# A change to a kernel

A Trainium2 kernel in raw Bass. Each change is traced through the code before it is run; then its result is given, and at the end why.

## The inputs

From the reference program:

~~~python
kernel_name = 'mk_flamingo_gated_d1_seqx_r4_1289a8'
~~~

The reference program's inputs, by name, type and shape:

~~~text
x: float32 [32, 128, 256]
ctx_1024: float32 [32, 128, 256]
g_xattn: float32 [1]
g_ffn: float32 [1]
L0_xattn_w: float32 [1, 1, 256]
L0_xattn_u: float32 [1, 1, 256]
L0_ffn_clip_x: float32 [1]
L0_ffn_clip_down: float32 [1]
L0_ffn_w_gate: float32 [704, 256]
L0_ffn_w_up: float32 [704, 256]
L0_ffn_w_down: float32 [256, 704]
~~~

## The kernel

This version passes the check below. Parts that the changes do not touch are left out, as marked.

~~~python
from contextlib import ExitStack
import concourse.bass as bass
from concourse import mybir
ALU = mybir.AluOpType
ACT = mybir.ActivationFunctionType
AX = mybir.AxisListType
F32 = mybir.dt.float32
BF16 = mybir.dt.bfloat16
I8 = mybir.dt.int8
P = 128
QMAX = 127.0
EPS = 1e-5
def wait(engine, semaphore, value):
    if isinstance(value, int) and value <= 0:
        return
    engine.wait_ge(semaphore, value)
def gated_rwkv_ffn(nc, x, ctx_kv, g_xattn, g_ffn, w, u, clip_x, clip_down, w_gate, w_up, w_down, out):
    SEQS, T, C = x.shape
    I = w_gate.shape[0]
    CH = C // P
    GS = 4
    GROUPS = SEQS // GS
    UNIT = GS * T
    GC = GS * C
    TOK = SEQS * T
    KI = I // P
    IR = I - KI * P
    KA = KI + 1
    BT = 1024
    BLOCKS = TOK // BT
    HB = KI * BT + BT // 2
    CK = 8
    CHUNKS = C // CK
    PAIRS = CHUNKS // 2
    CG = C // P
    LAGS = 2 * T - 1
    SLOTS = 6
    BANKS = 6
    HALF = CK * SEQS
    assert T == P and IR == P // 2 and UNIT == 512 and CH == 2 and 2 * HALF == 512 and CG == 2
    with ExitStack() as stack:
        def sb(name, shape, dt=F32):
            return stack.enter_context(nc.sbuf_tensor(name, shape, dt))
        def sem(name):
# ... lines 45 to 51 stand in the diff
        w_scale = sb("w_scale", [P, 2, KA])
        ident = sb("ident", [P, P])
        ident_b = sb("ident_b", [P, P], BF16)
# ... lines 55 to 67 stand in the diff
        w_intb = sb("w_intb", [P, WC], BF16)
        ekp = hidden[:, 0:2 * SEQS * C]
        ek, pk = [ekp.rearrange("p (c q b) -> p q c b", q=2, b=SEQS)[:, q, :, :] for q in range(2)]
        at = 2 * SEQS * C
        ring = [hidden[:, at + i * GC:at + (i + 1) * GC] for i in range(SLOTS)]
# ... lines 73 to 92 stand in the diff
        silu_even = [silu_out[:, 0, :], h8_space[:, 0:BT]]
        up_even = [up_out[:, :], h8_space[:, BT:2 * BT]]
# ... lines 95 to 102 stand in the diff
            before = 0 if b == 0 else KA + 2 * (b - 1)
            return before + (k + 1 if b == 0 else 1 + k // (KA // 2))
        EVEN = (KA + 1) // 2
        ODD = KA // 2
        SUMS = TOK // (2 * T)
        dve_sums = [n for n in range(SUMS) if n >= SUMS - 8 and n % 4 >= 2]
        pool_sums = [n for n in range(SUMS) if n not in dve_sums]
        def turned(g):
            return ps[:, 2 * (g % 3):2 * (g % 3) + 2, :].rearrange("p a n -> p (a n)")
        def group(tile, g):
            return tile[:, :, g * GS:(g + 1) * GS]
        names = ["g_x", "g_f", "clx", "cld", "tanh_x", "tanh_f", "sgx", "sgd", "s_x", "inv_x", "s_h", "inv_h",
                 "top", "out_scale"]
        S = {n: small[:, i:i + 1] for i, n in enumerate(names)}
# ... lines 117 to 119 left out
        top_all = small[:, 28:29]
        w_inv = sb("w_inv", [P, 2, KA])
        down_diag = sb("down_diag", [P, CH, P])
        mix_scale = sb("mix_scale", [P, 2, KA])
        bn1 = sb("bn1", [P, GS, 6])
        mv1 = sb("mv1", [P, SEQS, 2])
        ve1 = sb("ve1", [P, GS])
# ... lines 127 to 138 stand in the diff
            "ones_set", "ident_set", "flip_set", "lags_set", "lag_done", "lag_stored",
            "tanh_done", "clips_done", "prep",
# ... lines 141 to 149 stand in the diff
        ring_in = [sem(f"ring_in{i}") for i in range(SLOTS)]
        weights_in = s["gate_in"], s["up_in"], s["down_in"]
        block = stack.enter_context(nc.Block())
        x_v = x.rearrange("b t c -> t b c")
        ctx_v = ctx_kv.rearrange("b t c -> t b c")
# ... lines 155 to 162 stand in the diff
                sp.dma_start(S[name], src.rearrange("(a b) -> a b", a=1).broadcast_to([P, 1])) \
                    .then_inc(s[name + "_in"], 16)
            def load_ctx(g):
                if g >= SLOTS:
                    sp.wait_ge(s["ctx_back"], g - SLOTS + 1)
                sp.dma_start(ring[g % SLOTS].rearrange("p (b c) -> p b c", c=C),
                             ctx_v[:, g * GS:(g + 1) * GS, :]).then_inc(ring_in[g % SLOTS], 16)
            def load_x(g):
                sp.dma_start(seqs(x_all, g * GS, GS), x_v[:, g * GS:(g + 1) * GS, :]).then_inc(x_in[g], 16)
            def load_lags(j):
# ... lines 173 to 175 left out
                else:
                    sp.wait_ge(s["ab_done"], before - GROUPS + 1)
                src = bass.AP(lag_dram, j * CK * LAGS, [[1, P], [LAGS, CK], [1, T]])
                sp.dma_start(lag_tile(j), src).then_inc(ring_in[(GROUPS + j) % SLOTS], 16)
# ... lines 180 to 222 left out
        def _(pool):
# ... lines 224 to 228 left out
            for i, value in enumerate((-0.5, EPS, -1.0)):
                nc.gpsimd.memset(consts[:, i, :], value).then_inc(s["ones_set"], 1)
# ... lines 231 to 234 left out
            nc.gpsimd.tensor_copy(ident_b[:, :], ident[:, :]).then_inc(s["ident_set"], 1)
# ... lines 236 to 238 left out
            def rstd1(g):
                pool.wait_ge(s["mv1_done"], g + 1)
                mean, var = mv1[:, g * GS:(g + 1) * GS, 0], mv1[:, g * GS:(g + 1) * GS, 1]
                nr, mr = nr1[:, g * GS:(g + 1) * GS], mr1[:, g * GS:(g + 1) * GS]
                nc.gpsimd.tensor_tensor(ve1[:, :], var, consts[:, 1, :], ALU.add).then_inc(s["ve1_done"], 1)
                pool.wait_ge(s["ve1_done"], g + 1)
                nc.gpsimd.tensor_tensor(rs1[:, :], ve1[:, :], consts[:, 0, :], ALU.pow).then_inc(s["rs1_done"], 1)
# ... lines 246 to 289 stand in the diff
                nc.gpsimd.tensor_tensor(xs, xs, ffn[n // 4 % 2][:, n % 4, :], ALU.add).then_inc(s["sum_done"], 1)
        @block.scalar
        def _(act):
            act.wait_ge(s["g_x_in"], 16)
            nc.scalar.activation(S["tanh_x"], S["g_x"], ACT.Tanh).then_inc(s["tanh_done"], 1)
            nc.scalar.preload_act_table_set("natural_log_exp_and_others")
            def lag_weights():
# ... lines 297 to 303 left out
                nc.scalar.activation(lag_w[:, :, T - 1], wu[:, CG:2 * CG], ACT.Exp).then_inc(s["lag_done"], 1)
                act.wait_ge(s["lag_done"], CG + 1)
                act.dma_start(lag_dram[:, :], lag_w.rearrange("p i j -> p (i j)")).then_inc(s["lag_stored"], 16)
            def exp_k(g):
                act.wait_ge(s["ctx_back"], g + 1)
                nc.scalar.activation(group(ek, g), turned(g).rearrange("p (b c) -> p c b", c=C), ACT.Exp).then_inc(s["ek_done"], 1)
            def exp_z(g):
                if g in DVE_Z:
                    act.wait_ge(s["z1_done"], DVE_Z.index(g) + 1)
                    nc.scalar.activation(ez[:, :, g * GS:(g + 1) * GS],
                                         z1[:, DVE_Z.index(g) % 2, :].rearrange("p (b c) -> p c b", c=C),
                                         ACT.Exp).then_inc(s["ez_done"], 1)
                    return
                act.wait_ge(s["sc1_done"], g + 1)
                xs = seqs(x_all[:, :], g * GS, GS)
                for i in range(GS):
                    n = g * GS + i
# ... lines 321 to 345 stand in the diff
                for i in range(parts):
                    last = nc.scalar.activation(w_int[:, i * cols:(i + 1) * cols], w_nat[m][:, i * cols:(i + 1) * cols],
                                                ACT.Copy, scale=inverse[:, i:i + 1])
                last.then_inc(s["w_quant"], 1)
            def cast_weights(m):
                act.wait_ge(s["w_quant"], m + 1)
                wait(act, s["w_turned"], m)
                nc.scalar.activation(w_intb[:, :], w_int[:, :], ACT.Copy).then_inc(s["w_cast"], 1)
            def keep_weights(m):
                act.wait_ge(s["w_turned"], m + 1)
                banks = ps[:, TURN:TURN + 2, 0:KA * P // 2].bitcast(BF16)
                dst = (wgT[:, :, :], wuT[:, :, :], wdT[:, :, :].rearrange("p k (h n) -> p h k n", n=P))[m]
                if m == 2:
                    banks = banks.rearrange("p h (k n) -> p h k n", n=P)
                nc.scalar.activation(dst, banks, ACT.Copy).then_inc(s["w_stored"], 1)
            def exp_clips():
                act.wait_ge(s["clx_in"], 16)
                nc.scalar.activation(S["sgx"], S["clx"], ACT.Exp, scale=-1.0).then_inc(s["clips_done"], 1)
                act.wait_ge(s["cld_in"], 16)
                nc.scalar.activation(S["sgd"], S["cld"], ACT.Exp, scale=-1.0).then_inc(s["clips_done"], 1)
            def tanh_ffn():
                nc.scalar.preload_act_table(ACT.Silu)
                act.wait_ge(s["g_f_in"], 16)
                nc.scalar.activation(S["tanh_f"], S["g_f"], ACT.Tanh).then_inc(s["tanh_done"], 1)
            lag_weights()
            AHEAD = 5
            for g in range(GROUPS + AHEAD):
                if g < GROUPS:
                    exp_z(g)
# ... lines 375 to 382 stand in the diff
                if m == 8:
                    keep_weights(0)
                    quantise_weights(1)
                    cast_weights(1)
                if m == 11:
                    keep_weights(1)
                    quantise_weights(2)
                    cast_weights(2)
                if m == 14:
# ... lines 392 to 413 stand in the diff
                    act.wait_ge(s["gate_done"], KA * b + k + 1)
                    if b == 0 and k == 0:
                        act.wait_ge(s["scale_x"], 1)
                    even = EVEN * b + k // 2
                    if k % 2 == 0:
                        wait(act, s["h_even"], even - 1)
                    else:
                        wait(act, s["h_odd"], ODD * (b + 1) + k // 2)
                    nc.scalar.activation(silu_out[:, 1, 0:cols] if k % 2 else silu_even[even % 2], banks[0],
                                         ACT.Silu, scale=mix_scale[:, 0, k:k + 1]).then_inc(s["silu_done"], 1)
                    if k % 2 == 0:
# ... lines 425 to 430 stand in the diff
                    if k == 0:
                        wait(act, s["down_done"], 4 * (b - 1))
                    cols = slice(k * BT, min(end * BT, HB))
                    nc.scalar.activation(hq[:, b % 2, cols], h8[:, b % 2, cols], ACT.Copy).then_inc(s["hq_done"], 1)
        @block.vector
        def _(dve):
            prep = [0]
            def link(ins):
                prep[0] += 1
                ins.then_inc(s["prep"], 1)
                dve.wait_ge(s["prep"], prep[0])
            def product(g):
                dve.wait_ge(s["ek_done"], g + 1)
                nc.vector.tensor_tensor(group(pk, g), group(ek, g), turned(g).rearrange("p (b c) -> p c b", c=C),
                                        ALU.mult).then_inc(s["pk_done"], 1)
            def weight_scales(m):
                dve.wait_ge(weights_in[m], 48 if m < 2 else 32)
                rows = w_nat[m].rearrange("p (k c) -> p k c", c=C if m < 2 else KA * P)
                scale, inverse = (w_scale[:, m, :], w_inv[:, m, :]) if m < 2 else (down_scale, down_inv)
                link(nc.vector.tensor_reduce(scale, rows, AX.X, ALU.max, apply_absolute_value=True))
                link(nc.vector.tensor_scalar(scale, scale, 1.0 / QMAX, None, ALU.mult))
                nc.vector.reciprocal(inverse, scale).then_inc(s["w_rec"], 1)
            def stats1(g):
                dve.wait_ge(x_in[g], 16)
                wait(dve, s["mv1_done"], g)
                xs = seqs(x_all[:, :], g * GS, GS)
                for i in range(GS):
                    last = nc.vector.bn_stats(bn1[:, i, :], xs[:, i, :])
                last.then_inc(s["bn1_done"], 1)
                dve.wait_ge(s["bn1_done"], g + 1)
                for i in range(GS):
                    last = nc.vector.bn_aggr(mv1[:, g * GS + i, :], bn1[:, i, :])
                last.then_inc(s["mv1_done"], 1)
            def normalise1(g):
                i = DVE_Z.index(g)
                dve.wait_ge(s["sc1_done"], g + 1)
                wait(dve, s["ez_done"], DVE_Z[i - 2] + 1 if i >= 2 else 0)
                for k in range(GS):
                    n = g * GS + k
# ... lines 470 to 513 stand in the diff
                    link(nc.vector.tensor_scalar(S[n], S[n], 1.0, None, ALU.add))
                    link(nc.vector.reciprocal(S[n], S[n]))
            def down_diagonals():
                for h in range(CH):
                    link(nc.vector.tensor_scalar(down_diag[:, h, :], ident[:, :], down_scale[:, h:h + 1], None,
                                                 ALU.mult))
            for g in range(GROUPS):
                stats1(g)
                if g - 1 in DVE_Z:
# ... lines 523 to 539 stand in the diff
                    weight_scales(1)
                if m == 9:
# ... lines 542 to 560 stand in the diff
                dve.wait_ge(s[prefix + "T"], 1)
# ... lines 562 to 576 stand in the diff
                cols = BT if k < KI else BT // 2
                dve.wait_ge(s["silu_done"], KA * b + k + 3)
                dve.wait_ge(s["up_done"], KA * b + k + 1)
                nc.vector.scalar_tensor_tensor(
                    hidden[:, bass.ds(b * HB + k * BT, cols)],
                    ps[:, 6:8, :].rearrange("p a n -> p (a n)")[:, 0:cols],
                    mix_scale[:, 1, k:k + 1], silu_out[:, 1, 0:cols], ALU.mult, ALU.mult).then_inc(s["h_odd"], 1)
            def peak(b, k):
                cols = BT if k < KI else BT // 2
                if k % 2:
                    dve.wait_ge(s["h_odd"], ODD * (b + 1) + k // 2 + 1)
                else:
# ... lines 589 to 599 stand in the diff
                peak(b, 1)
                multiply(b, 3)
                peak(b, 3)
# ... lines 603 to 612 stand in the diff
            def quantise_h(b):
                for k, end in pieces(b):
                    if k == 0:
                        wait(dve, s["hq_done"], piece(b - 2, KA - 1) if b >= 2 else 0)
                    last = min(end * BT, HB)
                    nc.vector.tensor_scalar(h8[:, b % 2, k * BT:last], hidden[:, b * HB + k * BT:b * HB + last],
                                            S["inv_h"], None, ALU.mult).then_inc(s["h8_done"], 1)
            quantise_h(0)
            dve.wait_ge(s["tanh_done"], 2)
            link(nc.vector.tensor_tensor(S["out_scale"], S["s_h"], S["tanh_f"], ALU.mult))
# ... lines 623 to 626 left out
            for b in range(BLOCKS):
                if b + 2 < BLOCKS:
                    quantise_h(b + 2)
                for i in range(4):
# ... lines 631 to 633 left out
                    nc.vector.tensor_tensor(ffn[b % 2][:, i, :].rearrange("p (j c) -> p j c", c=C),
                                            ps[:, 4 * (b % 2) + i, :].rearrange("p (j c) -> p j c", c=C),
                                            down_row[:, :, :], ALU.mult).then_inc(s["ffn_done"], 1)
                for n in [n for n in dve_sums if n // 4 == b]:
                    dve.wait_ge(s["ffn_done"], n + 1)
                    xs = x_all[:, n * 2 * C:(n + 1) * 2 * C]
                    nc.vector.tensor_tensor(xs, xs, ffn[b % 2][:, n % 4, :], ALU.add).then_inc(s["dve_sum_done"], 1)
        @block.tensor
        def _(pe):
            def reverse(g):
                pe.wait_ge(ring_in[g % SLOTS], 16 * (g // SLOTS + 1))
                wait(pe, s["pk_done"], g - 2)
                for i in range(2):
                    half = slice(i * GC // 2, (i + 1) * GC // 2)
                    last = nc.tensor.matmul(turned(g)[:, half], flip[:, :], ring[g % SLOTS][:, half], start=True, stop=True)
                last.then_inc(s["ctx_back"], 1)
            def accumulate(j):
                n = GROUPS + j
# ... lines 652 to 658 stand in the diff
                                            ekp[:, (j * CK + c) * 2 * SEQS:(j * CK + end) * 2 * SEQS], start=True, stop=True)
                last.then_inc(s["ab_done"], 1)
            def turn_weights(m):
                pe.wait_ge(s["w_cast"], m + 1)
                wait(pe, s["w_stored"], m)
                for h in range(CH):
                    bank = ps[:, TURN + h, 0:KA * P // 2].bitcast(BF16)
                    for k in range(KA):
# ... lines 667 to 684 stand in the diff
            for j in range(CHUNKS):
# ... lines 686 to 693 stand in the diff
                                    ident[:, :]).then_inc(s[prefix + "T"], 1)
# ... lines 695 to 703 stand in the diff
                        elif k % 2 == 0:
                            pe.wait_ge(s["up_kept"], EVEN * (b + 1) + k // 2)
# ... lines 706 to 725 stand in the diff
                last = nc.tensor.matmul(ps[:, 6, h * P:(h + 1) * P], ones[:, :], down_diag[:, h, :], start=True, stop=True)
            last.then_inc(s["row_ps"], 1)
            def down(b, sl):
                for first, end in pieces(b):
                    pe.wait_ge(s["hq_done"], piece(b, first))
                    for i in range(4):
                        if first == 0:
                            wait(pe, s["ffn_done"], 4 * (b - 2) + i + 1)
                        for k in range(first, end):
                            for j in range(2):
# ... lines 736 to 738 left out
                                else:
                                    rows_ = slice(IR, P) if t * P >= BT // 2 else slice(0, IR)
                                    col = KI * BT + t * P % (BT // 2)
                                    lhs, rhs = hq[rows_, sl, col:col + P], wdT[rows_, KI, :]
                                last = nc.tensor.matmul(ps[:, 4 * sl + i, j * C:(j + 1) * C], lhs, rhs,
# ... lines 744 to 766 left out
~~~

## The check

Each version is built for the chip and then run in the instruction-level simulator with its race detector on. The run must end, and the outputs must be finite and agree with the reference within bounds. A version can fail by a data race, a semaphore race, a deadlock, NaN or inf, wrong values, a read of memory that it has not written, or a refusal by the build. The simulator fills memory that was never written with NaN and refuses most reads of bytes that still belong to an earlier tile. The race detector takes semaphore waits and drains, with what follows from them, as order. Queue order serves between TensorE's matmuls and transposes, except in the row-tile case below; on another engine it does not order a compute instruction's write after an earlier compute instruction's read, whatever the distance. It also counts as data races, when nothing orders them, two engines on one PSUM bank and 32-partition quadrant, reads included; two matmuls from different row tiles of one tiling mode into one bank and quadrant; and two Pool instructions in which different Q7 cores both read or both write the same 16 partitions, the cores being counted from each operand's start partition. A wait on an engine's compute instruction covers its earlier compute instructions. Most reads of SBUF or PSUM bytes last written under another tensor's name are refused, padding included.

## Change 1, to the kernel above

~~~diff
--- before.py
+++ after.py
@@ -45,7 +45,7 @@
             return stack.enter_context(nc.semaphore(name))
         x_all = sb("x_all", [P, SEQS * C])
         z_t = sb("z_t", [P, CH, TOK])
-        xq = sb("xq", [P, 2, 2, CH, 512], BF16)
+        early = sb("early", [P, 4 * UNIT])
         wgT = sb("wgT", [P, CH, KA * P], BF16)
         wuT = sb("wuT", [P, CH, KA * P], BF16)
         wdT = sb("wdT", [P, KA, C], BF16)
@@ -55,13 +55,12 @@
         ones = sb("ones", [P, P])
         flip = sb("flip", [P, P])
         small = sb("small", [P, 64])
-        peaks = sb("peaks", [P, GROUPS])
         h_peaks = sb("h_peaks", [P, BLOCKS * KA])
         down_row = sb("down_row", [P, 2, C])
         silu_out = sb("silu_out", [P, 2, BT])
         up_out = sb("up_out", [P, BT])
         hidden = sb("hidden", [P, BLOCKS * HB])
-        x8 = sb("x8", [P, 2, CH, 512], I8)
+        lows = sb("lows", [P, UNIT])
         h8_space = sb("h8_space", [P, 2 * HB // 4])
         WC = KA * C
         w_int = sb("w_int", [P, WC], I8)
@@ -73,20 +72,23 @@
         assert at + SLOTS * GC <= BLOCKS * HB and CK * T == GC
         def lag_tile(j):
             return ring[(GROUPS + j) % SLOTS].rearrange("p (g t) -> p g t", t=T)
-        z_all = hidden[:, 0:SEQS * C]
         z_flat = z_t[:, :, :].rearrange("p h n -> p (h n)")
         ez = z_flat.rearrange("p (c b) -> p c b", b=SEQS)
         late = silu_out[:, :, :].rearrange("p s n -> p (s n)")
         den = h8_space[:, WC:WC + 2 * 512].rearrange("p (s n) -> p s n", s=2)
         rden = late[:, 0:2 * 512].rearrange("p (s n) -> p s n", s=2)
-        mixed = late[:, 2 * 512:4 * 512].rearrange("p (s c b) -> p s c b", s=2, b=SEQS)
+        num = late[:, 2 * 512:4 * 512].rearrange("p (s n) -> p s n", s=2)
         lnd = up_out[:, 0:512]
         DVE_Z = 0, 2, 4, 6
         z1 = late[:, 0:2 * GC].rearrange("p (s n) -> p s n", s=2)
         lag_w = up_out[:, 512:512 + CG * LAGS].rearrange("p (i j) -> p i j", i=CG)
         lag_row = down_row[:, :, :].rearrange("p j c -> p (j c)")[:, 0:LAGS]
-        xq_flat = xq[:, :, :, :, :].rearrange("p a b c d -> p (a b c d)").bitcast(F32)
-        w_nat = [xq_flat[:, 0:WC], h8_space[:, 0:WC], xq_flat[:, 0:WC]]
+        w_nat = [early[:, 0:WC], h8_space[:, 0:WC], early[:, 0:WC]]
+        highs = early[:, 3 * UNIT:4 * UNIT]
+        q8 = z_flat[:, TOK:TOK + TOK // 2].bitcast(I8)
+        QB = 4
+        qb = [z_flat[:, TOK + TOK // 2 + i * UNIT:TOK + TOK // 2 + (i + 1) * UNIT].bitcast(BF16) for i in range(QB)]
+        qT = z_flat[:, 0:TOK].bitcast(BF16).rearrange("p (h n) -> p h n", h=CH)
         hq = z_flat[:, 0:HB].bitcast(BF16).rearrange("p (s n) -> p s n", s=2)
         ffn = [tile.rearrange("p (s n) -> p s n", s=4) for tile in (z_flat[:, HB:HB + 4 * 512], late)]
         h8 = h8_space[:, :].bitcast(I8).rearrange("p (s n) -> p s n", s=2)
@@ -95,8 +97,16 @@
         lag_dram = nc.dram_tensor("lag_w", [P, CG * LAGS], F32, kind="Internal")
         ps = stack.enter_context(nc.psum_tensor("ps", [P, 8, 512], F32))
         TURN = 6
-        def z_bank(g):
-            return (2, 6, 0)[g % 3]
+        def turned_q(g):
+            return ps[:, 5 + 2 * (g % 2), :].bitcast(BF16).rearrange("p (h n) -> p h n", h=CH)
+        def pair_banks(m, q):
+            first = 2 * m % BANKS
+            banks = ps[:, first:first + 2, :].rearrange("p k n -> p (k n)")
+            return banks.rearrange("p (c q b) -> p q c b", q=2, b=SEQS)[:, q, :, :]
+        def by_sequence(tile, m):
+            return tile[:, m % 2, :].rearrange("p (c b) -> p b c", b=SEQS)
+        def pair_x(m):
+            return x_all[:, :].rearrange("p (b c) -> p b c", c=C)[:, :, 2 * m * CK:2 * (m + 1) * CK]
         def pieces(b):
             return [(k, k + 1) for k in range(KA)] if b == 0 else [(0, KA // 2), (KA // 2, KA)]
         def piece(b, k):
@@ -127,12 +137,15 @@
         rs1 = sb("rs1", [P, GS])
         nr1 = sb("nr1", [P, SEQS])
         mr1 = sb("mr1", [P, SEQS])
-        bn2 = sb("bn2", [P, SEQS, 2, 6])
-        mv2 = sb("mv2", [P, SEQS, 2])
-        ve2 = sb("ve2", [P, GS])
-        rs2 = sb("rs2", [P, SEQS])
-        nr2 = sb("nr2", [P, SEQS])
-        mr2 = sb("mr2", [P, SEQS])
+        PARTS = 3
+        part_pairs = [0, 8, 13, PAIRS]
+        bn2 = sb("bn2", [P, SEQS, 2 * PARTS, 3])
+        early_n = sb("early_n", [P, 4])
+        late_n = sb("late_n", [P, 3])
+        row = {n: sb("row_" + n, [P, SEQS])[:, :] for n in ("mean", "rs", "a", "b")}
+        for i, n in enumerate(("sum", "m2", "ln", "sq", "var", "hi", "lo", "peak")):
+            row[n] = up_out[:, 512 + i * SEQS:512 + (i + 1) * SEQS]
+        wide = up_out[:, 768:1024].rearrange("p (i n) -> p i n", i=2)
         consts = sb("consts", [P, 3, GS])
         s = {n: sem(n) for n in (
             "gate_in", "up_in", "down_in", "g_x_in", "g_f_in", "clx_in", "cld_in", "w_in", "u_in",
@@ -141,9 +154,9 @@
             "w_rec", "w_quant", "w_cast", "w_turned", "w_stored",
             "ctx_back", "ek_done", "pk_done", "ab_done", "den_done", "ln_done", "rden_done", "mix_done", "x1_done",
             "bn1_done", "mv1_done", "ve1_done", "rs1_done", "sc1_done", "z1_done", "ez_done",
-            "bn2_done", "mv2_done", "ve2_done", "rs2_done", "sc2_done", "z_done", "z_last", "zT", "z_kept", "peak_done",
+            "x1_last", "extremes_done", "num_done", "counts_set", "m2_done", "ln2_done", "rs2_done", "q8_done", "qb_done", "qT_done", "q_kept",
             "top_done", "topT",
-            "scale_x", "x8_done", "xq_done", "gate_done", "up_done", "silu_done", "up_kept", "h_even", "h_odd",
+            "scale_x", "gate_done", "up_done", "silu_done", "up_kept", "h_even", "h_odd",
             "hpeak_done", "h_top_done", "h_topT", "row_ps",
             "h8_done", "hq_done", "down_done", "ffn_done", "sum_done", "dve_sum_done", "out_done")}
         x_in = [sem(f"x_in{g}") for g in range(GROUPS)]
@@ -155,8 +168,6 @@
         out_v = out.rearrange("b t c -> t b c")
         def seqs(tile, first, n):
             return tile[:, first * C:(first + n) * C].rearrange("p (b c) -> p b c", c=C)
-        def half_bank(j, q):
-            return ps[:, j % BANKS, :].rearrange("p (c q b) -> p q c b", q=2, b=SEQS)[:, q, :, :]
         @block.sync
         def _(sp):
             def load_values(name, src):
@@ -246,44 +257,34 @@
                 pool.wait_ge(s["rs1_done"], g + 1)
                 nc.gpsimd.tensor_tensor(nr, rs1[:, :], consts[:, 2, :], ALU.mult)
                 nc.gpsimd.tensor_tensor(mr, rs1[:, :], mean, ALU.mult).then_inc(s["sc1_done"], 1)
-            def rstd2(g):
-                pool.wait_ge(s["mv2_done"], g + 1)
-                mean, var = mv2[:, g * GS:(g + 1) * GS, 0], mv2[:, g * GS:(g + 1) * GS, 1]
-                rs, nr, mr = [t[:, g * GS:(g + 1) * GS] for t in (rs2, nr2, mr2)]
-                nc.gpsimd.tensor_tensor(ve2[:, :], var, consts[:, 1, :], ALU.add).then_inc(s["ve2_done"], 1)
-                pool.wait_ge(s["ve2_done"], g + 1)
-                nc.gpsimd.tensor_tensor(rs, ve2[:, :], consts[:, 0, :], ALU.pow).then_inc(s["rs2_done"], 1)
-                pool.wait_ge(s["rs2_done"], 2 * g + 1)
-                nc.gpsimd.tensor_tensor(nr, rs, consts[:, 2, :], ALU.mult).then_inc(s["rs2_done"], 1)
-                pool.wait_ge(s["rs2_done"], 2 * g + 2)
-                nc.gpsimd.tensor_tensor(mr, nr, mean, ALU.mult).then_inc(s["sc2_done"], 1)
+            for i, n in enumerate((8 * CK, 8 * CK, 5 * CK, 5 * CK)):
+                nc.gpsimd.memset(early_n[:, i:i + 1], float(n))
+            for i, n in enumerate((26 * CK, 3 * CK, 3 * CK)):
+                last = nc.gpsimd.memset(late_n[:, i:i + 1], float(n))
+            last.then_inc(s["counts_set"], 1)
             def residual(m):
-                pool.wait_ge(s["mix_done"], 2 * m + 2)
-                xs = x_all[:, :].rearrange("p (b c) -> p b c", c=C)[:, :, 2 * m * CK:2 * (m + 1) * CK]
-                nc.gpsimd.tensor_tensor(xs, xs, mixed[:, m % 2, :, :].rearrange("p c b -> p b c"),
-                                        ALU.add).then_inc(s["x1_done"], 1)
+                pool.wait_ge(s["num_done"], m + 1)
+                pool.wait_ge(s["rden_done"], m + 1)
+                nc.gpsimd.tensor_tensor(num[:, m % 2, :], num[:, m % 2, :], rden[:, m % 2, :], ALU.mult).then_inc(s["mix_done"], 1)
+                pool.wait_ge(s["mix_done"], m + 1)
+                nc.gpsimd.tensor_tensor(pair_x(m), pair_x(m), by_sequence(num, m), ALU.add).then_inc(s["x1_done"], 1)
             for g in range(GROUPS):
                 rstd1(g)
-            for m in range(PAIRS):
+            for m in range(PAIRS - 1):
                 residual(m)
-            def normalise_last(g):
-                n = g * GS + GS - 1
-                pool.wait_ge(s["sc2_done"], g + 1)
-                nc.gpsimd.tensor_scalar(z_all[:, n * C:(n + 1) * C], x_all[:, n * C:(n + 1) * C], rs2[:, n:n + 1],
-                                        mr2[:, n:n + 1], ALU.mult, ALU.add).then_inc(s["z_last"], 1)
-            rstd2(0)
-            for g in range(GROUPS):
-                if g + 1 < GROUPS:
-                    rstd2(g + 1)
-                normalise_last(g)
-            with pool.Fori(0, BLOCKS // 2) as pair:
-                b = 2 * pair
-                for i in range(2 * EVEN):
-                    half, k = i // EVEN, 2 * (i % EVEN)
-                    pool.wait_ge(s["silu_done"], KA * (b + half) + k + 3)
-                    pool.wait_ge(s["up_kept"], EVEN * (b + 1) + i + 1)
-                    nc.gpsimd.tensor_tensor(hidden[:, bass.ds((b + half) * HB + k * BT, BT)], silu_even[i % 2],
-                                            up_even[i % 2], ALU.mult).then_inc(s["h_even"], 1)
+            def cast_q(g):
+                pool.wait_ge(s["q8_done"], g + 1)
+                wait(pool, s["qT_done"], g - QB + 1)
+                nc.gpsimd.tensor_copy(qb[g % QB], q8[:, g * GC:(g + 1) * GC]).then_inc(s["qb_done"], 1)
+            for b in range(BLOCKS):
+                for i in range(EVEN):
+                    k, even = 2 * i, EVEN * b + i
+                    pool.wait_ge(s["silu_done"], KA * b + k + 3)
+                    pool.wait_ge(s["up_kept"], even + EVEN + 1)
+                    nc.gpsimd.tensor_tensor(hidden[:, b * HB + k * BT:b * HB + (k + 1) * BT], silu_even[even % 2],
+                                            up_even[even % 2], ALU.mult).then_inc(s["h_even"], 1)
+                    if i < 2 and b + 1 < BLOCKS:
+                        cast_q(2 * (b + 1) + i)
             for n in pool_sums:
                 pool.wait_ge(s["ffn_done"], n + 1)
                 xs = x_all[:, n * 2 * C:(n + 1) * 2 * C]
@@ -321,25 +322,30 @@
                     last = nc.scalar.activation(ez[:, :, n], xs[:, i, :], ACT.Exp,
                                                 scale=nr1[:, n:n + 1], bias=mr1[:, n:n + 1])
                 last.then_inc(s["ez_done"], 1)
+            def numerator(m):
+                act.wait_ge(s["den_done"], m + 1)
+                wait(act, s["x1_done"], m - 1)
+                nc.scalar.activation(num[:, m % 2, :].rearrange("p (c b) -> p c b", b=SEQS), pair_banks(m, 1), ACT.Copy,
+                                     scale=S["tanh_x"]).then_inc(s["num_done"], 1)
             def reciprocal(m):
-                act.wait_ge(s["den_done"], 2 * m + 2)
+                act.wait_ge(s["den_done"], m + 1)
                 wait(act, s["rden_done"], m)
                 nc.scalar.activation(lnd, den[:, m % 2, :], ACT.Ln).then_inc(s["ln_done"], 1)
                 act.wait_ge(s["ln_done"], m + 1)
-                wait(act, s["mix_done"], 2 * m - 2)
+                wait(act, s["mix_done"], m - 1)
                 nc.scalar.activation(rden[:, m % 2, :], lnd, ACT.Exp, scale=-1.0).then_inc(s["rden_done"], 1)
-            def normalise(g):
-                act.wait_ge(s["sc2_done"], g + 1)
-                xs = seqs(x_all[:, :], g * GS, GS)
-                for i in range(GS - 1):
-                    n = g * GS + i
-                    last = nc.scalar.activation(z_all[:, n * C:(n + 1) * C], xs[:, i, :], ACT.Identity,
-                                                scale=rs2[:, n:n + 1], bias=mr2[:, n:n + 1])
-                last.then_inc(s["z_done"], 1)
-            def keep_z(g):
-                act.wait_ge(s["zT"], g + 1)
-                nc.scalar.activation(z_t[:, :, g * UNIT:(g + 1) * UNIT], ps[:, z_bank(g):z_bank(g) + 2, :],
-                                     ACT.Copy).then_inc(s["z_kept"], 1)
+            def rstd2():
+                act.wait_ge(s["m2_done"], 1)
+                nc.scalar.activation(row["ln"], row["m2"], ACT.Ln, bias=consts[:, 1, 0:1],
+                                     scale=1.0 / C).then_inc(s["ln2_done"], 1)
+                act.wait_ge(s["ln2_done"], 1)
+                nc.scalar.activation(row["rs"], row["ln"], ACT.Exp, scale=-0.5).then_inc(s["rs2_done"], 1)
+            def cast_first(g):
+                act.wait_ge(s["q8_done"], g + 1)
+                nc.scalar.activation(qb[g % QB], q8[:, g * GC:(g + 1) * GC], ACT.Copy).then_inc(s["qb_done"], 1)
+            def keep_q(g):
+                act.wait_ge(s["qT_done"], g + 1)
+                nc.scalar.activation(qT[:, :, g * UNIT:(g + 1) * UNIT], turned_q(g), ACT.Copy).then_inc(s["q_kept"], 1)
             def quantise_weights(m):
                 act.wait_ge(s["w_rec"], m + 1)
                 cols, parts, inverse = (C, KA, w_inv[:, m, :]) if m < 2 else (KA * P, CH, down_inv)
@@ -375,8 +381,11 @@
                 if g >= AHEAD:
                     exp_k(g - AHEAD)
             act.wait_ge(s["lag_stored"], 16)
+            act.wait_ge(s["tanh_done"], 1)
             for m in range(PAIRS):
                 reciprocal(m)
+                if m + 1 < PAIRS:
+                    numerator(m)
                 if m == 4:
                     quantise_weights(0)
                     cast_weights(0)
@@ -392,22 +401,14 @@
                     keep_weights(2)
                 if m == 12:
                     exp_clips()
+            rstd2()
             tanh_ffn()
-            normalise(0)
-            for g in range(1, GROUPS):
-                normalise(g)
-                keep_z(g - 1)
-            def cast_x(b, sl):
-                for j in range(2):
-                    act.wait_ge(s["x8_done"], 2 * b + j + 1)
-                    wait(act, s["up_done"], KA * (b - 1))
-                    nc.scalar.activation(xq[:, sl, j, :, :], x8[:, j, :, :], ACT.Copy).then_inc(s["xq_done"], 1)
-            keep_z(GROUPS - 1)
-            cast_x(0, 0)
+            cast_first(0)
+            cast_first(1)
+            keep_q(0)
+            keep_q(1)
             for b in range(BLOCKS):
                 for k in range(KA):
-                    if k == 2 and b + 1 < BLOCKS:
-                        cast_x(b + 1, (b + 1) % 2)
                     cols = BT if k < KI else BT // 2
                     banks = [ps[:, 4 * (k % 2) + 2 * m:4 * (k % 2) + 2 * m + 2, :].rearrange("p a n -> p (a n)")[:, 0:cols]
                              for m in range(2)]
@@ -425,6 +426,9 @@
                         act.wait_ge(s["up_done"], KA * b + k + 1)
                         nc.scalar.activation(up_even[even % 2], banks[1], ACT.Copy,
                                              scale=mix_scale[:, 1, k:k + 1]).then_inc(s["up_kept"], 1)
+                    if k == 4 and b + 1 < BLOCKS:
+                        keep_q(2 * b + 2)
+                        keep_q(2 * b + 3)
             for b in range(BLOCKS):
                 for k, end in pieces(b):
                     act.wait_ge(s["h8_done"], piece(b, k))
@@ -470,44 +474,53 @@
                     last = nc.vector.tensor_scalar(z1[:, i % 2, k * C:(k + 1) * C], x_all[:, n * C:(n + 1) * C],
                                                    nr1[:, n:n + 1], mr1[:, n:n + 1], ALU.mult, ALU.add)
                 last.then_inc(s["z1_done"], 1)
-            def stats2(n, h):
-                return nc.vector.bn_stats(bn2[:, n, h, :], x_all[:, n * C + h * P:n * C + (h + 1) * P])
-            def early_stats(first, n):
-                dve.wait_ge(s["x1_done"], PAIRS // 2)
+            def stats2(part, first, n):
+                begin, end = part_pairs[part:part + 2]
+                at_, cols = begin * 2 * CK, (end - begin) * 2 * CK
+                dve.wait_ge(s["x1_done"], min(end, PAIRS - 1))
                 for i in range(first, first + n):
-                    stats2(i, 0)
-            def late_stats(g):
-                dve.wait_ge(s["x1_done"], PAIRS)
-                for i in range(GS):
-                    last = stats2(g * GS + i, 1)
-                last.then_inc(s["bn2_done"], 1)
-                dve.wait_ge(s["bn2_done"], g + 1)
-                for i in range(GS):
-                    last = nc.vector.bn_aggr(mv2[:, g * GS + i, :], bn2[:, g * GS + i, :, :].rearrange("p h n -> p (h n)"))
-                last.then_inc(s["mv2_done"], 1)
-            def denominator(j):
-                dve.wait_ge(s["ab_done"], j + 1)
-                if j == 0:
+                    last = nc.vector.bn_stats(bn2[:, i, 2 * part:2 * part + 2, :].rearrange("p s f -> p (s f)"),
+                                              x_all[:, i * C + at_:i * C + at_ + cols])
+                return last
+            def merge(first, n, counts, mean, m2):
+                means, squares = bn2[:, :, first:first + n, 1], bn2[:, :, first:first + n, 2]
+                many = counts[:, 0:n].rearrange("p (o s) -> p o s", o=1).broadcast_to([P, SEQS, n])
+                wa, wb = [wide[:, i, 0:SEQS * n].rearrange("p (b s) -> p b s", s=n) for i in range(2)]
+                link(nc.vector.tensor_tensor(wa, means, many, ALU.mult))
+                link(nc.vector.tensor_reduce(row["sum"], wa, AX.X, ALU.add))
+                total = {4: 26 * CK, 3: C}[n]
+                link(nc.vector.tensor_scalar(mean, row["sum"], 1.0 / total, None, ALU.mult))
+                around = mean.rearrange("p (b o) -> p b o", o=1).broadcast_to([P, SEQS, n])
+                link(nc.vector.tensor_tensor(wa, means, around, ALU.subtract))
+                link(nc.vector.tensor_tensor(wb, wa, wa, ALU.mult))
+                link(nc.vector.tensor_tensor(wb, wb, many, ALU.mult))
+                link(nc.vector.tensor_tensor(wb, wb, squares, ALU.add))
+                return nc.vector.tensor_reduce(m2, wb, AX.X, ALU.add)
+            def denominator(m):
+                dve.wait_ge(s["ab_done"], 2 * m + 2)
+                if m == 0:
                     dve.wait_ge(s["ez_done"], GROUPS)
-                m, i = j // 2, j % 2
-                if i == 0:
-                    wait(dve, s["ln_done"], m - 1)
-                nc.vector.scalar_tensor_tensor(den[:, m % 2, i * HALF:(i + 1) * HALF].rearrange("p (c b) -> p c b", b=SEQS),
-                                               ez[:, j * CK:(j + 1) * CK, :], 1.0, half_bank(j, 0),
+                wait(dve, s["ln_done"], m - 1)
+                nc.vector.scalar_tensor_tensor(den[:, m % 2, :].rearrange("p (c b) -> p c b", b=SEQS),
+                                               ez[:, 2 * m * CK:2 * (m + 1) * CK, :], 1.0, pair_banks(m, 0),
                                                ALU.add, ALU.mult).then_inc(s["den_done"], 1)
-            def mix(j):
-                m, i = j // 2, j % 2
+            def residual_last():
+                m = PAIRS - 1
                 dve.wait_ge(s["rden_done"], m + 1)
-                if i == 0:
-                    wait(dve, s["x1_done"], m - 1)
-                nc.vector.scalar_tensor_tensor(mixed[:, m % 2, i * CK:(i + 1) * CK, :], half_bank(j, 1), S["tanh_x"],
-                                               rden[:, m % 2, i * HALF:(i + 1) * HALF].rearrange("p (c b) -> p c b", b=SEQS),
-                                               ALU.mult, ALU.mult).then_inc(s["mix_done"], 1)
-            def peak_z(g):
-                dve.wait_ge(s["z_done"], g + 1)
-                dve.wait_ge(s["z_last"], g + 1)
-                nc.vector.tensor_reduce(peaks[:, g:g + 1], z_all[:, g * GC:(g + 1) * GC], AX.X, ALU.max,
-                                        apply_absolute_value=True).then_inc(s["peak_done"], 1)
+                dve.wait_ge(s["tanh_done"], 1)
+                wait(dve, s["x1_done"], m - 1)
+                link(nc.vector.scalar_tensor_tensor(num[:, m % 2, :].rearrange("p (c b) -> p c b", b=SEQS),
+                                                    pair_banks(m, 1), S["tanh_x"],
+                                                    rden[:, m % 2, :].rearrange("p (c b) -> p c b", b=SEQS),
+                                                    ALU.mult, ALU.mult))
+                nc.vector.tensor_tensor(pair_x(m), pair_x(m), by_sequence(num, m), ALU.add).then_inc(s["x1_last"], 1)
+                dve.wait_ge(s["x1_last"], 1)
+            def extremes(m):
+                dve.wait_ge(s["x1_done"], min(m + 1, PAIRS - 1))
+                wait(dve, s["extremes_done"], 2 * m - 2)
+                for tile, op in ((highs, ALU.max), (lows[:, :], ALU.min)):
+                    run = tile.rearrange("p (b c) -> p b c", b=SEQS)
+                    nc.vector.tensor_tensor(run, pair_x(0) if m == 1 else run, pair_x(m), op).then_inc(s["extremes_done"], 1)
             def sigmoid_clips():
                 dve.wait_ge(s["clips_done"], 2)
                 for n in ("sgx", "sgd"):
@@ -523,17 +536,10 @@
                     normalise1(g - 1)
             for g in range(GROUPS):
                 product(g)
-            dve.wait_ge(s["tanh_done"], 1)
-            denominator(0)
-            denominator(1)
-            done = 0
             for m in range(PAIRS):
-                if m + 1 < PAIRS:
-                    denominator(2 * m + 2)
-                mix(2 * m)
-                if m + 1 < PAIRS:
-                    denominator(2 * m + 3)
-                mix(2 * m + 1)
+                denominator(m)
+                if m >= 3:
+                    extremes(m - 2)
                 if m == 3:
                     weight_scales(0)
                 if m == 6:
@@ -542,19 +548,37 @@
                     weight_scales(2)
                     dve.wait_ge(s["ident_set"], 2)
                     down_diagonals()
-                if m == 13:
+                if m == 14:
                     sigmoid_clips()
-                if m > 9:
-                    n = min(6, SEQS - done)
-                    early_stats(done, n)
-                    done += n
-            assert done == SEQS
-            for g in range(GROUPS):
-                if g >= 3:
-                    peak_z(g - 3)
-                late_stats(g)
-            for g in range(GROUPS - 3, GROUPS):
-                peak_z(g)
+                if 10 <= m < 14:
+                    stats2(0, 8 * (m - 10), 8)
+                if m == 14:
+                    stats2(1, 0, 8)
+            extremes(PAIRS - 2)
+            link(stats2(1, 8, SEQS - 8))
+            dve.wait_ge(s["counts_set"], 1)
+            dve.wait_ge(s["lag_stored"], 16)
+            link(merge(0, 4, early_n, row["mean"], row["m2"]))
+            link(nc.vector.tensor_copy(bn2[:, :, 3, 1], row["mean"]))
+            link(nc.vector.tensor_copy(bn2[:, :, 3, 2], row["m2"]))
+            residual_last()
+            link(stats2(2, 0, SEQS))
+            merge(3, 3, late_n, row["mean"], row["m2"]).then_inc(s["m2_done"], 1)
+            mean, rs, sq, var = [row[n] for n in ("mean", "rs", "sq", "var")]
+            extremes(PAIRS - 1)
+            dve.wait_ge(s["extremes_done"], 2 * (PAIRS - 1))
+            nc.vector.tensor_reduce(row["hi"], highs.rearrange("p (b c) -> p b c", b=SEQS), AX.X, ALU.max)
+            link(nc.vector.tensor_reduce(row["lo"], lows[:, :].rearrange("p (b c) -> p b c", b=SEQS), AX.X, ALU.min))
+            dve.wait_ge(s["m2_done"], 1)
+            nc.vector.tensor_tensor(row["hi"], row["hi"], mean, ALU.subtract)
+            nc.vector.tensor_tensor(row["lo"], mean, row["lo"], ALU.subtract)
+            link(nc.vector.tensor_scalar(var, row["m2"], 1.0 / C, EPS, ALU.mult, ALU.add))
+            nc.vector.tensor_tensor(row["peak"], row["hi"], row["lo"], ALU.max)
+            dve.wait_ge(s["rs2_done"], 1)
+            link(nc.vector.tensor_tensor(sq, rs, rs, ALU.mult))
+            link(nc.vector.scalar_tensor_tensor(sq, sq, -0.5, var, ALU.mult, ALU.mult))
+            link(nc.vector.scalar_tensor_tensor(rs, sq, 1.5, rs, ALU.add, ALU.mult))
+            link(nc.vector.tensor_tensor(row["peak"], row["peak"], rs, ALU.mult))
             def global_peak(tile, prefix, quotient, scale, inverse):
                 nc.vector.tensor_reduce(S["top"], tile, AX.X, ALU.max,
                                         apply_absolute_value=True).then_inc(s[prefix + "_done"], 1)
@@ -562,15 +586,18 @@
                 link(nc.vector.tensor_reduce(top_all, ps[:, 4, 0:P], AX.X, ALU.max))
                 link(nc.vector.tensor_scalar(scale, top_all, quotient, 1.0 / QMAX, ALU.mult, ALU.mult))
                 link(nc.vector.reciprocal(inverse, scale))
-            dve.wait_ge(s["peak_done"], GROUPS)
-            global_peak(peaks[:, :], "top", S["sgx"], S["s_x"], S["inv_x"])
+            global_peak(row["peak"], "top", S["sgx"], S["s_x"], S["inv_x"])
             nc.vector.sem_inc(s["h_odd"], ODD)
-            def quantise_x(b):
-                dve.wait_ge(s["z_kept"], 2 * b + 2)
-                for j in range(2):
-                    nc.vector.tensor_scalar(x8[:, j, :, :], z_t[:, :, bass.ds(b * BT + j * 512, 512)], S["inv_x"], None,
-                                            ALU.mult).then_inc(s["x8_done"], 1)
+            def quantise_x(g):
+                for i in range(GS):
+                    n = g * GS + i
+                    last = nc.vector.tensor_scalar(q8[:, n * C:(n + 1) * C], x_all[:, n * C:(n + 1) * C],
+                                                   row["a"][:, n:n + 1], row["b"][:, n:n + 1], ALU.mult, ALU.add)
+                last.then_inc(s["q8_done"], 1)
+            link(nc.vector.tensor_scalar(row["a"], rs, S["inv_x"], None, ALU.mult))
+            link(nc.vector.scalar_tensor_tensor(row["b"], mean, -1.0, row["a"], ALU.mult, ALU.mult))
             quantise_x(0)
+            quantise_x(1)
             nc.vector.tensor_scalar(mix_scale[:, :, :], w_scale[:, :, :], S["s_x"], None, ALU.mult).then_inc(s["scale_x"], 1)
             dve.wait_ge(s["scale_x"], 1)
             def multiply(b, k):
@@ -589,11 +616,10 @@
                     dve.wait_ge(s["h_even"], EVEN * b + k // 2 + 1)
                 nc.vector.tensor_reduce(h_peaks[:, bass.ds(KA * b + k, 1)], hidden[:, bass.ds(b * HB + k * BT, cols)],
                                         AX.X, ALU.max, apply_absolute_value=True).then_inc(s["hpeak_done"], 1)
-            def requantise_x(b):
-                dve.wait_ge(s["xq_done"], 2 * b)
-                quantise_x(b)
             def hidden_block(b, first, last):
-                requantise_x(b + 1) if not last else None
+                if not last:
+                    quantise_x(2 * b + 2)
+                    quantise_x(2 * b + 3)
                 peak(b - 1, 4) if not first else None
                 multiply(b, 1)
                 peak(b, 0)
@@ -603,10 +629,8 @@
                 multiply(b, 5)
                 peak(b, 2)
                 peak(b, 5)
-            hidden_block(0, True, False)
-            with dve.Fori(1, BLOCKS - 1) as b:
-                hidden_block(b, False, False)
-            hidden_block(BLOCKS - 1, False, True)
+            for b in range(BLOCKS):
+                hidden_block(b, b == 0, b == BLOCKS - 1)
             peak(BLOCKS - 1, 4)
             dve.wait_ge(s["hpeak_done"], BLOCKS * KA)
             global_peak(h_peaks[:, :], "h_top", S["sgd"], S["s_h"], S["inv_h"])
@@ -652,7 +676,8 @@
                 pe.wait_ge(ring_in[n % SLOTS], 16 * (n // SLOTS + 1))
                 if j == 0:
                     pe.wait_ge(s["pk_done"], GROUPS)
-                wait(pe, s["mix_done"], j - BANKS + 1)
+                wait(pe, s["den_done"], (j - BANKS) // 2 + 1)
+                wait(pe, s["num_done"], (j - BANKS) // 2 + 1)
                 for c in range(CK):
                     end = min(c + 2, CK)
                     last = nc.tensor.matmul(ps[:, j % BANKS, c * 2 * SEQS:end * 2 * SEQS], lag_tile(j)[:, c, :],
@@ -667,18 +692,14 @@
                         at_ = k * C + h * P if m < 2 else (h * KA + k) * P
                         last = nc.tensor.transpose(bank[:, k * P:(k + 1) * P], w_intb[:, at_:at_ + P], ident_b[:, :])
                 last.then_inc(s["w_turned"], 1)
-            def turn_z(g):
-                pe.wait_ge(s["z_done"], g + 1)
-                pe.wait_ge(s["z_last"], g + 1)
-                if g == 1:
-                    pe.wait_ge(s["w_stored"], 3)
-                wait(pe, s["z_kept"], g - 2)
+            def turn_q(g):
+                pe.wait_ge(s["qb_done"], g + 1)
+                wait(pe, s["q_kept"], g - 1)
                 for h in range(CH):
                     for i in range(GS):
-                        n = g * GS + i
-                        last = nc.tensor.transpose(ps[:, z_bank(g) + h, i * T:(i + 1) * T],
-                                                   z_all[:, n * C + h * P:n * C + (h + 1) * P], ident[:, :])
-                last.then_inc(s["zT"], 1)
+                        last = nc.tensor.transpose(turned_q(g)[:, h, i * T:(i + 1) * T],
+                                                   qb[g % QB][:, i * C + h * P:i * C + (h + 1) * P], ident_b[:, :])
+                last.then_inc(s["qT_done"], 1)
             pe.wait_ge(s["flip_set"], 1)
             for g in range(GROUPS):
                 reverse(g)
@@ -686,8 +707,6 @@
                 accumulate(j)
                 if j in (14, 21, 27):
                     turn_weights((14, 21, 27).index(j))
-            for g in range(GROUPS):
-                turn_z(g)
             def every_partition(prefix):
                 pe.wait_ge(s[prefix + "_done"], 1)
                 nc.tensor.transpose(ps[:, 4, 0:P], S["top"].broadcast_to([P, P]),
@@ -695,9 +714,16 @@
             every_partition("top")
             pe.sem_inc(s["up_kept"], EVEN)
             pe.sem_inc(s["silu_done"], 2)
-            pe.wait_ge(s["z_kept"], GROUPS - 1)
-            def gate_up(b, sl):
+            pe.wait_ge(s["w_stored"], 3)
+            turn_q(0)
+            turn_q(1)
+            def gate_up(b):
                 for k in range(KA):
+                    if k == KI and b + 1 < BLOCKS:
+                        pe.wait_ge(s["silu_done"], KA * b + k + 1)
+                        pe.wait_ge(s["h_odd"], ODD * (b + 1) + k // 2)
+                        turn_q(2 * b + 2)
+                        turn_q(2 * b + 3)
                     for m, wT in ((0, wgT), (1, wuT)):
                         if m == 0:
                             pe.wait_ge(s["silu_done"], KA * b + k + 1)
@@ -706,20 +732,18 @@
                         else:
                             pe.wait_ge(s["h_odd"], ODD * (b + 1) + k // 2)
                         for j in range(2):
-                            if k == 1 and m == 1 and j == 0:
-                                pe.wait_ge(s["z_kept"], GROUPS)
                             if k == 0 and m == 0:
-                                pe.wait_ge(s["xq_done"], 2 * b + j + 1)
+                                pe.wait_ge(s["q_kept"], 2 * b + j + 1)
                             for h in range(CH):
                                 dst = ps[:, 4 * (k % 2) + 2 * m + j, :] if k < KI else \
                                     ps[j * IR:(j + 1) * IR, 4 * (k % 2) + 2 * m, :]
                                 rows_ = P if k < KI else IR
-                                last = nc.tensor.matmul(dst, wT[:, h, k * P:k * P + rows_], xq[:, sl, j, h, :],
+                                last = nc.tensor.matmul(dst, wT[:, h, k * P:k * P + rows_],
+                                                        qT[:, h, b * BT + j * 512:b * BT + (j + 1) * 512],
                                                         start=(h == 0), stop=(h == CH - 1))
                         last.then_inc(s[("gate_done", "up_done")[m]], 1)
-            with pe.Fori(0, BLOCKS, 2) as b:
-                for sl in range(2):
-                    gate_up(b + sl, sl)
+            for b in range(BLOCKS):
+                gate_up(b)
             pe.wait_ge(s["h_odd"], ODD * (BLOCKS + 1))
             every_partition("h_top")
             for h in range(CH):
~~~

### Trace

1. Diff inventory, in order.
- Buffers: `xq` becomes `early` and `x8` becomes `lows`. `peaks` goes. `z_all` and `mixed` become `num`. New views of `z_flat` are `q8`, `qb`, `qT`.
- PSUM: `z_bank` becomes `turned_q` (banks 5, 7), and `half_bank` becomes `pair_banks`.
- Statistics: `bn2` is reshaped; `early_n`, `late_n`, `row`, `wide` appear; `mv2` and its kin go.
- Semaphores: `x1_last`, `extremes_done`, `num_done`, `q8_done`, `qb_done`, `qT_done`, `q_kept` and others.
- Pool: `residual` multiplies and adds, `cast_q` is new, and the loop is unrolled.
- ACT: `numerator`, `rstd2`, `cast_first`, `keep_q`.
- DVE: pairwise `denominator`, `merge`, `residual_last`, `extremes`, `quantise_x` by group.
- PE: `accumulate` waits, `turn_q`, and `gate_up` reading `qT`.

2. Constants. `2 * HALF == 512` gives SEQS=32, so GROUPS=8, TOK=4096, BLOCKS=4, PAIRS=16. The h pieces give KA=6, KI=5, EVEN=ODD=3, HB=5632, WC=1536.

3. Space. In bytes per partition:
- x_all and z_t: 65536. early: 8192. wgT, wuT, wdT: 9216.
- ident, ones, flip: 1536. ident_b and small: 512. h_peaks: 96.
- down_row 2048, silu_out 8192, up_out 4096, hidden 90112, lows 2048, h8_space 11264.
- w_int and w_intb: 4608. down_diag: 1024. bn2: 2304. rows: 512.
- mv1, nr1, mr1: 512. bn1: 96. w_scale, w_inv, mix_scale, consts: 192. ve1, rs1, early_n, late_n: 60.

The sum is 212156, against about 208 KiB. Rounding small tensors up adds about 130. Lines 117-119 are left out; the printed lines fit.

4. Views. `early[:, 0:1536]` holds weights and `highs` is words 1536..2047, so they are disjoint. In `z_flat`, `qT` is words 0..4095, `q8` 4096..6143 (8192 int8 = 32*256), and `qb` 6144..8191. All lie over `ez`. Could `q8` overwrite `ez` under a reader? `denominator(15)` is its last reader, and `residual_last` waits `rden_done` 16, which follows `den_done` 16. Closed.

5. Scratch in `up_out`. `row` uses 512..767 and `wide` 768..1023, over `lag_w` (512..1021). DVE waits `lag_stored` 16 before its first merge, and `lnd` ends at 511. `up_even[0]` later covers everything, but ACT writes it after `up_done`, which follows `q_kept`, `q8_done` and the linked row reads. Closed.

6. Pair loop slots. `accumulate(6)` needs `den_done` 1 and `num_done` 1, which are pair 0, the old user of banks 0 and 1. j=5 gives (-1)//2+1=0 and skips. j=31 needs 13, pair 12, banks 0,1. `numerator(m)` waits `den_done` m+1, so ACT and DVE do not share these banks at once. It writes `num[m%2]` after `x1_done` m-1, that is residual(m-2). `rden` waits `mix_done` m-1, the multiply of m-2. `den` waits `ln_done` m-1. These reuse counts agree.

7. First write of `num` over `z1`: ACT read `z1` in `exp_z`, and its own queue order would not suffice. `numerator(0)` waits `den_done` 1, and `denominator(0)` waits `ez_done` 8, so the read is covered.

8. Could the waits form a cycle? ACT at m needs DVE `den_done` m+1 and Pool's residual of m-2, whose numerator was issued two trips earlier. PE at j=14 waits `w_cast` 1, issued on ACT at m=4. At j=21 it waits for ACT m=8, needing `ab_done` 18; at j=27 for m=11, needing 24. All are already posted. DVE at m=14 needs `x1_done` 13, available after denominators 0..12. `sigmoid_clips` needs ACT m=12. No cycle.

9. Last pair. ACT skips numerator 15. DVE reads banks 30%6 = 0,1, writes `num[1]` after `x1_done` 14, adds, and waits `x1_last`. `stats2(2)` waits `x1_done` 15. `extremes` runs 1..13 in the loop, then 14 and 15, giving 30 increments, matching `2 * (PAIRS - 1)`.

10. Statistics. Parts have 128, 80 and 48 columns. Even/odd halves count 64, 40 and 24, equal to `early_n` and to `late_n` entries 1 and 2; 208 = 26*CK is entry 0. The merge sums n*(mean_i-mean)^2 + M2. Its wide area needs 32*4=128 words each, and has them. The Trainium skill does not give the field order of `bn_stats`; fields 1 and 2 are taken as mean and M2. `counts_set` covers all the memsets. DVE steps are linked, and unlinked ones (`hi`, `lo`, `peak`) precede a linked one before use. `rs*(1.5-0.5*var*rs^2)` refines ACT's rsqrt. The peak is max(hi-mean, mean-lo)*rs, the absolute maximum of z.

11. Quantisation. a = rs*inv_x and b = -mean*a, so x*a+b = z*inv_x in int8, as before up to rounding. `qb_done` is incremented by ACT for g=0,1 and by Pool from g=2. Could Pool's increment satisfy PE's wait for ACT? `cast_q(2)` follows a Pool wait `silu_done` 3, hence ACT's Silu after both `cast_first`. Ordered. `cast_q(4)` reuses `qb[0]` after `qT_done` 1.

12. `turn_q` banks. Groups 0 and 1 use banks 5 and 7 after `top_done` and `w_stored` 3. ACT's read of bank 5 in numerator(14) is behind `x1_done` 15. At k=5 `gate_up` itself uses only banks 4 and 6 (`4*(k%2)+2*m`). Before turning, PE waits `silu_done` 6b+6; less the initial 2 that covers k=3. `h_odd` 3(b+1)+2, less 3, covers multiplies 1 and 3. Banks 5 and 7 are therefore read out. DVE's `multiply(b, 5)` reads 512 columns, bank 6 only, while ACT keeps 7. The next block's k=1 writes 5 and 7 after k=0 waited `q_kept` 2b+3 and 2b+4. The skill's PSUM page makes same-bank access by two engines a collision; none is found.

13. Hand-over in a block: DVE quantises 2b+2 and 2b+3 at its start. Pool casts after even products k=0 and k=2. PE turns before k=5; ACT keeps after `up_kept` of k=4. Each precedes what waits on it. For the last block all are skipped.

14. Later overlays (`hq`, `ffn[0]` over `q8`/`qb`) follow `h_top`, after every `h_even`, which covers Pool's earlier casts. Operands: 1-byte SBUF copies on Pool, and bf16 transposes into bf16 PSUM with aligned even runs, which the PSUM page allows.

15. Forecast: the riskiest new access is `turn_q` into banks 5 and 7 in the middle of a block, closed by the two waits at `k == KI` and by `q_kept` at the next k=0. The residual risks are the tight SBUF total and the `bn_stats` field order. No fault follows from the printed lines, so a pass is expected.

Verdict before the run: it passes the check (chance of passing: 85 in 100).

### Result

The version passed the check. It also gave the right result on a Trainium2 chip.

## Why change 1 passed

A near version failed with a data race:

~~~text
PsumBankConflict: PSUM bank conflict (core 0): DVE READ(ps) and the earlier Activation READ(ps) both use PSUM bank 0, partitions 0-31, and nothing orders them: the earlier instruction is Activation instruction #34 and engine DVE is only synchronized with Activation instructions through #33.
Prior Instruction I-472 : ACT Activation wait:S[ab_done]>=2 out=[dt.float32@silu_out_set+1024:[[2048, 128], [1, 512]]] in=[dt.float32@ps_set+32:[[4096, 128], [64, 16], [1, 32]], 0, dt.float32@small_set+4:[[64, 128], [1, 1]], 0] func=ActivationFunctionType.Copy  update:S[num_done]++1
[cut]
~~~

From that version to this one:

~~~diff
--- before.py
+++ after.py
@@ -324,5 +324,5 @@
                 last.then_inc(s["ez_done"], 1)
             def numerator(m):
-                act.wait_ge(s["ab_done"], 2 * m + 2)
+                act.wait_ge(s["den_done"], m + 1)
                 wait(act, s["x1_done"], m - 1)
                 nc.scalar.activation(num[:, m % 2, :].rearrange("p (c b) -> p c b", b=SEQS), pair_banks(m, 1), ACT.Copy,
@@ -384,6 +384,7 @@
             act.wait_ge(s["tanh_done"], 1)
             for m in range(PAIRS):
-                numerator(m)
                 reciprocal(m)
+                if m + 1 < PAIRS:
+                    numerator(m)
                 if m == 4:
                     quantise_weights(0)
@@ -506,7 +507,11 @@
             def residual_last():
                 m = PAIRS - 1
-                dve.wait_ge(s["num_done"], m + 1)
                 dve.wait_ge(s["rden_done"], m + 1)
-                link(nc.vector.tensor_tensor(num[:, m % 2, :], num[:, m % 2, :], rden[:, m % 2, :], ALU.mult))
+                dve.wait_ge(s["tanh_done"], 1)
+                wait(dve, s["x1_done"], m - 1)
+                link(nc.vector.scalar_tensor_tensor(num[:, m % 2, :].rearrange("p (c b) -> p c b", b=SEQS),
+                                                    pair_banks(m, 1), S["tanh_x"],
+                                                    rden[:, m % 2, :].rearrange("p (c b) -> p c b", b=SEQS),
+                                                    ALU.mult, ALU.mult))
                 nc.vector.tensor_tensor(pair_x(m), pair_x(m), by_sequence(num, m), ALU.add).then_inc(s["x1_last"], 1)
                 dve.wait_ge(s["x1_last"], 1)
@@ -544,5 +549,5 @@
                     dve.wait_ge(s["ident_set"], 2)
                     down_diagonals()
-                if m == 7:
+                if m == 14:
                     sigmoid_clips()
                 if 10 <= m < 14:
~~~

The most exposed place is the pair banks. For each pair m below 15, DVE's `denominator(m)` reads the even slots through `pair_banks(m, 0)`, and ACT's `numerator(m)` reads the odd ones through `pair_banks(m, 1)`. The columns are disjoint, but the two banks and all quadrants are the same.

What keeps them apart is ACT's `act.wait_ge(s["den_done"], m + 1)`, in `numerator` and already in `reciprocal(m)` just before it: `den_done` is incremented by the denominator itself, so ACT reads after DVE has finished.

The near version waited on `ab_done` at `2 * m + 2`, the very count on which `denominator` waits, and called `numerator(m)` before `reciprocal(m)`. Its message shows ACT I-472 with `S[ab_done]>=2`, updating `num_done`: this is `numerator(0)`. The DVE read, on bank 0, partitions 0-31, is not named, but only `denominator(0)` fits: the products are over before `accumulate(0)`, which waits `pk_done`, and each later DVE read of bank 0 follows a matmul that waited `num_done` 1 or more. PE's completion released both engines and nothing ordered one after the other.

The deciding rule is in the message, and the Trainium skill's PSUM page agrees: two engines may not use one bank and quadrant at once, reads included.

Reuse is closed too: `accumulate` waits for `den_done` and `num_done` of the pair that last held the bank, for example 1 and 1 at j=6, 13 and 13 at j=31.

The trace in hindsight. The forecast was right. Step 6 decided it: "`numerator(m)` waits `den_done` m+1, so ACT and DVE do not share these banks at once". Step 15 instead named `turn_q` as the riskiest access; step 12's counts for it hold.

Step 1 is false in "`z_all` and `mixed` become `num`": only `mixed` does; `z_all`, a view of `hidden`, is removed.

The other numbers recount, including 212156 bytes, 30 increments of `extremes_done` and the `silu_done` wait of 6b+6.

Step 3 rested on left-out lines and on "about 130" of rounding; the build settles that it fits. Step 10 guessed the `bn_stats` field order; the check and the chip's right result support it.

To carry over. When a change lets a second engine read a PSUM bank and quadrant that another engine also reads, check that a wait, or what follows from one, puts one read after the other's completion and not merely both after the matmuls that filled the bank, even where the columns are disjoint.
